# Pad-row writes shared between two DMA-issuing engines, and the Vector engine's bank-register loads and destination indexing rescheduled in the routed tile loop

A Trainium2 kernel in raw Bass, reviewed for correctness before it was run.

## The reference

~~~python
import numpy as np
import jax
import jax.numpy as jnp
def _softmax(x, axis=-1):
    return jax.nn.softmax(x, axis=axis)
def _gelu(x):
    return jax.nn.gelu(x, approximate=True)
def _silu(x):
    return jax.nn.silu(x)
def _sigmoid(x):
    return jax.nn.sigmoid(x)
def _layernorm(x, axis=-1, eps=1e-05):
    m = jnp.mean(x, axis=axis, keepdims=True)
    v = jnp.var(x, axis=axis, keepdims=True)
    return (x - m) / jnp.sqrt(v + eps)
def _scatter_add(tgt, idx, src, axis=0):
    return tgt.at[idx].add(src)
def _segment_sum(src, seg, n):
    return jax.ops.segment_sum(src, seg, n)
kernel_name = 'mk_seq_postln_d1_jaxref_r8_235fc1'
def setup_inputs(seed: int=0):
    np.random.seed(seed)
    _w = jnp.asarray
    def _L0_attn_setup():
        import jax, jax.numpy as jnp
        import numpy as np
        B, N, D, H = (4, 256, 128, 8)
        HD = D // H
        TEMPER = 1.0
        LN_EPS = 1e-05
        def _leaky(x):
            return jnp.where(x > 0, x, 0.01 * x)
        key = jax.random.key(seed)
        ks = jax.random.split(key, 6)
        return {'h': jax.random.normal(ks[0], (B, N, D), dtype=jnp.float32), 'Wl': jax.random.normal(ks[1], (D, D), dtype=jnp.float32) * D ** (-0.5), 'Wr': jax.random.normal(ks[2], (D, D), dtype=jnp.float32) * D ** (-0.5), 'att_l': jax.random.normal(ks[3], (1, HD), dtype=jnp.float32) * HD ** (-0.5), 'att_r': jax.random.normal(ks[4], (1, HD), dtype=jnp.float32) * HD ** (-0.5), 'Wf': jax.random.normal(ks[5], (D, D), dtype=jnp.float32) * D ** (-0.5), 'ln_gamma': jnp.ones((D,), dtype=jnp.float32), 'ln_beta': jnp.zeros((D,), dtype=jnp.float32)}
    _L0_attn_in = _L0_attn_setup()
    def _L0_ffn_setup():
        import jax, jax.numpy as jnp
        import numpy as np
        D_MODEL = 128
        D_HIDDEN = 512
        NUM_BANKS = 16
        NUM_SELECTED = 2
        key = jax.random.key(seed)
        ks = jax.random.split(key, 7)
        s = 0.02
        return {'tensor': jax.random.normal(ks[0], (4, 128, D_MODEL), dtype=jnp.float32), 'Wr': jax.random.normal(ks[1], (D_MODEL, NUM_BANKS), dtype=jnp.float32) * s, 'br': jnp.zeros((NUM_BANKS,), dtype=jnp.float32), 'W1': jax.random.normal(ks[2], (NUM_BANKS, D_MODEL, D_HIDDEN), dtype=jnp.float32) * s, 'b1': jnp.zeros((NUM_BANKS, D_HIDDEN), dtype=jnp.float32), 'W2': jax.random.normal(ks[3], (NUM_BANKS, D_HIDDEN, D_MODEL), dtype=jnp.float32) * s, 'b2': jnp.zeros((NUM_BANKS, D_MODEL), dtype=jnp.float32)}
    _L0_ffn_in = _L0_ffn_setup()
    _d = {'L0_attn_h': _L0_attn_in['h'], 'L0_attn_Wl': _L0_attn_in['Wl'], 'L0_attn_Wr': _L0_attn_in['Wr'], 'L0_attn_att_l': _L0_attn_in['att_l'], 'L0_attn_att_r': _L0_attn_in['att_r'], 'L0_attn_Wf': _L0_attn_in['Wf'], 'L0_attn_ln_gamma': _L0_attn_in['ln_gamma'], 'L0_attn_ln_beta': _L0_attn_in['ln_beta'], 'L0_ffn_Wr': _L0_ffn_in['Wr'], 'L0_ffn_br': _L0_ffn_in['br'], 'L0_ffn_W1': _L0_ffn_in['W1'], 'L0_ffn_b1': _L0_ffn_in['b1'], 'L0_ffn_W2': _L0_ffn_in['W2'], 'L0_ffn_b2': _L0_ffn_in['b2']}
    _x0 = _d['L0_attn_h']
    _d['L0_attn_h'] = jax.random.normal(jax.random.fold_in(jax.random.key(seed), 1), (8, 256, 128), dtype=_x0.dtype)
    del _x0
    return _d
def reference(L0_attn_h, L0_attn_Wl, L0_attn_Wr, L0_attn_att_l, L0_attn_att_r, L0_attn_Wf, L0_attn_ln_gamma, L0_attn_ln_beta, L0_ffn_Wr, L0_ffn_br, L0_ffn_W1, L0_ffn_b1, L0_ffn_W2, L0_ffn_b2):
    def _L0_attn_ref(h, Wl, Wr, att_l, att_r, Wf, ln_gamma, ln_beta):
        import jax, jax.numpy as jnp
        import numpy as np
        B, N, D, H = (4, 256, 128, 8)
        HD = D // H
        TEMPER = 1.0
        LN_EPS = 1e-05
        def _leaky(x):
            return jnp.where(x > 0, x, 0.01 * x)
        b, n, d = h.shape
        fl = (h @ Wl.T).reshape(b, n, H, HD).transpose(0, 2, 1, 3)
        fr = (h @ Wr.T).reshape(b, n, H, HD).transpose(0, 2, 1, 3)
        sl = jnp.einsum('bhnd,d->bhn', _leaky(fl), att_l[0])
        sr = jnp.einsum('bhnd,d->bhn', _leaky(fr), att_r[0])
        score = (sl[:, :, :, None] + sr[:, :, None, :]) / TEMPER
        p = jax.nn.softmax(score, axis=-1)
        ctx = jnp.einsum('bhnm,bhmd->bhnd', p, fr)
        h_sa = ctx.transpose(0, 2, 1, 3).reshape(b, n, d)
        fh = h_sa @ Wf.T
        y = h + fh
        mu = jnp.mean(y, axis=-1, keepdims=True)
        var = jnp.mean(jnp.square(y - mu), axis=-1, keepdims=True)
        return (y - mu) * jax.lax.rsqrt(var + LN_EPS) * ln_gamma + ln_beta
    def _L0_ffn_ref(tensor, Wr, br, W1, b1, W2, b2):
        import jax, jax.numpy as jnp
        import numpy as np
        D_MODEL = 128
        D_HIDDEN = 512
        NUM_BANKS = 16
        NUM_SELECTED = 2
        logits = jnp.einsum('bsd,de->bse', tensor, Wr) + br
        probs = jax.nn.softmax(logits, axis=-1)
        topv, topi = jax.lax.top_k(probs, NUM_SELECTED)
        gate = jnp.sum(jax.nn.one_hot(topi, NUM_BANKS, dtype=tensor.dtype) * topv[..., None], axis=-2)
        h = jax.nn.relu(jnp.einsum('bsd,edh->bseh', tensor, W1) + b1)
        y = jnp.einsum('bseh,ehm->bsem', h, W2) + b2
        out = jnp.einsum('bse,bsem->bsm', gate, y)
        return out
    x = L0_attn_h
    x = _layernorm(x + _L0_attn_ref(x, L0_attn_Wl, L0_attn_Wr, L0_attn_att_l, L0_attn_att_r, L0_attn_Wf, L0_attn_ln_gamma, L0_attn_ln_beta), axis=-1)
    x = _layernorm(x + _L0_ffn_ref(x, L0_ffn_Wr, L0_ffn_br, L0_ffn_W1, L0_ffn_b1, L0_ffn_W2, L0_ffn_b2), axis=-1)
    return x
_drawn_inputs = setup_inputs
def setup_inputs(seed=0):
    import zlib
    import numpy as np
    out = dict(_drawn_inputs(seed))
    spreads = {'L0_attn_ln_gamma': (1.0, 0.2),
     'L0_attn_ln_beta': (0.0, 0.1),
     'L0_ffn_br': (0.0, 0.619),
     'L0_ffn_b1': (0.0, 0.8),
     'L0_ffn_b2': (0.0, 0.625)}
    factors = {'L0_attn_Wl': 8.0,
     'L0_attn_att_l': 8.0,
     'L0_ffn_Wr': 3.81,
     'L0_ffn_W1': 7.143,
     'L0_ffn_W2': 5.526}
    for name, (base, spread) in spreads.items():
        noise = np.random.default_rng([zlib.crc32(name.encode()), seed]).standard_normal(out[name].shape)
        drawn = base * np.exp(spread * noise) if base else spread * noise
        out[name] = jnp.asarray(drawn.astype(out[name].dtype))
    for name, factor in factors.items():
        out[name] = (out[name] * factor).astype(out[name].dtype)
    return out
~~~

## The kernel before

This version passed the check below.

Parts that the change does not touch are left out, as marked.

~~~python
import numpy as np
import concourse.bass as bass
from concourse import mybir
from contextlib import ExitStack
P = 128
B, N, D = 8, 256, 128
H, HD = 8, 16
E, F = 16, 512
TOK = B * N
NT = TOK // P
NCH = 4
TC = NT // NCH
CW = TC * P
FC = F // P
K2 = 2
Q = (TOK * K2 + E * (P - 1)) // P
LN_EPS = 1e-5
REGION = TOK + P
REG_T = REGION // P
XROWS = E * REGION + P
W = D + 3
DEPTH = 4
YROWS = K2 * TOK + Q * P
def columns(widths):
    at, out = 0, {}
    for name, w in widths:
        out[name] = (at, at + w)
        at += w
    return out, at
PCOLS0, PW0 = columns([("wr_t", D), ("wl_t", D), ("att_r", 1), ("att_l", 1)])
PCOLS, PW = columns([("wf_t", D), ("gamma", D), ("beta", D), ("gate_w", E), ("gate_b", E), ("b1_t", E * FC)])
CCOLS0, CWID0 = columns([("same_head", D), ("head_of", H), ("head_first", H)])
CCOLS, CWID = columns([("ident", P), ("before", P), ("token", NT), ("iota_e", E), ("dump", Q), ("pad_row", 3),
                       ("region", E), ("bank_before", E * E), ("tile_floor", E * E), ("tile", 1), ("start", E),
                       ("minus_half", TC)])
def shape_constants():
# ... lines 37 to 49 left out
    put("dump", P * np.arange(Q)[None])
    put("pad_row", np.concatenate([K2 * TOK + p, np.full_like(p, -1), np.ones_like(p)], axis=1))
    put("region", REGION * e[None])
    put("bank_before", (e[None, :] < e[:, None]).reshape(1, -1))
    put("tile_floor", np.broadcast_to(P * e[None, :], (E, E)).reshape(1, -1))
# ... lines 55 to 58 left out
def routed_block(nc, h, h_t, first_params, params, first_consts, consts, w1, w2, b2, out, x_rows, y_rows):
    f32, bf16, f16 = mybir.dt.float32, mybir.dt.bfloat16, mybir.dt.float16
    i32, u32 = mybir.dt.int32, mybir.dt.uint32
    ALU, ACT, AX = mybir.AluOpType, mybir.ActivationFunctionType, mybir.AxisListType.X
    ctx = ExitStack()
    with ctx:
        def sb(name, shape, dt=f32):
            return ctx.enter_context(nc.sbuf_tensor(name, shape, dt))
        def sem(name):
            return ctx.enter_context(nc.semaphore(name))
# ... lines 69 to 73 left out
        h_sb = sb("h_sb", [P, NT, D])
        ht_sb = sb("ht_sb", [D, TOK])
        w1_sb = sb("w1_sb", [D, E * F])
        w2_sb = sb("w2_sb", [P, E * F])
# ... lines 78 to 121 left out
        slot = sb("slot", [P, NT * K2], i32)
        pads_at = sb("pads_at", [1, E], i32)
        pad_rows = sb("pad_rows", [P, W])
        ntl = sb("ntl", [P, E])
        cmp = sb("cmp", [P, E * E])
# ... lines 127 to 133 left out
        tile_row = sb("tile_row", [1, Q], i32)
        bank = sb("bank", [1, Q + DEPTH], i32)
        dst = sb("dst", [P, Q], i32)
        xg = sb("xg", [P, DEPTH, W])
        xt = sb("xt", [D, 2, P])
        yo = sb("yo", [P, DEPTH, D])
        first = sb("first", [P, 1])
        sent = sb("sent", [P, 1])
# ... lines 142 to 145 left out
        bk = [ctx.enter_context(nc.psum_tensor(f"bank{i}", [P, 512], f32)) for i in range(8)]
# ... lines 147 to 155 left out
        ones_ready, blocks_ready, before_ready = sem("ones_ready"), sem("blocks_ready"), sem("before_ready")
        hbeta_ready, tags_ready = sem("hbeta_ready"), sem("tags_ready")
        dve_link, pool_link, tag_link = sem("dve_link"), sem("pool_link"), sem("tag_link")
        fr_ready, fl_ready = sem("fr_ready"), sem("fl_ready")
        low_r_ready, pos_l_ready = sem("low_r_ready"), sem("pos_l_ready")
        leaky_r_ready, leaky_l_ready = sem("leaky_r_ready"), sem("leaky_l_ready")
        sr_ready, negmax_ready, col_ready, csumd_ready = (
            sem("sr_ready"), sem("negmax_ready"), sem("col_ready"), sem("csumd_ready"))
        sl_ready, g_ready, g_copied = sem("sl_ready"), sem("g_ready"), sem("g_copied")
        d1_ready, row_ready = sem("d1_ready"), sem("row_ready")
        scale_ready, scale_t_ready, scale_t_copied = sem("scale_ready"), sem("scale_t_ready"), sem("scale_t_copied")
        fh_ready, y_ready = sem("fh_ready"), sem("y_ready")
        mv_ready = [sem(f"mv_ready{n}") for n in range(3)]
        rstd_ready = [sem(f"rstd_ready{n}") for n in range(3)]
        yn_ready, z_ready, x1_ready = sem("yn_ready"), sem("z_ready"), sem("x1_ready")
        x1t_ready, x1t_copied = sem("x1t_ready"), sem("x1t_copied")
        lg_ready, both_ready, rank_ready, rank_read = (
            sem("lg_ready"), sem("both_ready"), sem("rank_ready"), sem("rank_read"))
        exin_ready, exo_ready = sem("exin_ready"), sem("exo_ready")
        slot_ready, dispatched, pads_at_ready, pads_ready, pads_out = (
            sem("slot_ready"), sem("dispatched"), sem("pads_at_ready"), sem("pads_ready"), sem("pads_out"))
        row_bank_ready, tiles_turned, tiles_ready = sem("row_bank_ready"), sem("tiles_turned"), sem("tiles_ready")
        x_in = [sem(f"x_in{k}") for k in range(DEPTH)]
        scattered = [sem(f"scattered{k}") for k in range(DEPTH)]
        xt_done, xt_copied, dst_ready = sem("xt_done"), sem("xt_copied"), sem("dst_ready")
        w1_ready, up_low, up_high = sem("w1_ready"), sem("up_low"), sem("up_high")
        relu_dve, relu_act = sem("relu_dve"), sem("relu_act")
        down_done, yo_ready = sem("down_done"), sem("yo_ready")
        y_in = [sem(f"y_in{j}") for j in range(NCH)]
        y1_scaled, y1_added, res_ready, out_done = sem("y1_scaled"), sem("y1_added"), sem("res_ready"), sem("out_done")
        block = ctx.enter_context(nc.Block())
        h_v = h.rearrange("b (p u) d -> p b (u d)", u=2)
        out_v = out.rearrange("b (p u) d -> p b (u d)", u=2)
        yb_v = y_rows[0:TOK, :].rearrange("(b p u) d -> p b (u d)", p=P, u=2)
        ya_v = y_rows[TOK:2 * TOK, :].rearrange("(b p u) d -> p b (u d)", p=P, u=2)
        def by_batch(t, j):
            return t[:, TC * j:TC * (j + 1), :].rearrange("p (b u) d -> p b (u d)", u=2)
        def tiles(j):
            return slice(TC * j, TC * (j + 1))
        def by_tile(a):
            return a[:, :].rearrange("p (t d) -> p t d", t=TC)
        def loop(engine, step):
            full = Q // DEPTH
            for k in range(DEPTH):
                step(k, k, 0)
            with engine.Fori(1, full) as i:
                for k in range(DEPTH):
                    step(DEPTH * i + k, k, i)
            for q in range(DEPTH * full, Q):
                step(q, q % DEPTH, full)
        def known(q):
            return isinstance(q, int)
        def wave(stages):
            for r in range(NCH + len(stages) - 1):
                for k in reversed(range(len(stages))):
                    if stages[k] is not None and 0 <= r - k < NCH:
                        stages[k](r - k)
        @block.sync
        def _(sp):
            sp.dma_start(par0[:, :], first_params[:, :]).then_inc(par0_in, 16)
            for j in range(NCH):
                sp.dma_start(ht_sb[:, j * CW:(j + 1) * CW], h_t[:, j * CW:(j + 1) * CW]).then_inc(ht_in[j], 16)
            for j in range(NCH):
                sp.dma_start(by_batch(h_sb, j), h_v[:, 2 * j:2 * j + 2, :]).then_inc(h_in[j], 16)
            for e in range(0, E, 4):
                sp.dma_start(w1_sb[:, e * F:(e + 4) * F], w1[:, e * F:(e + 4) * F]).then_inc(w_in, 16)
                sp.dma_start(w2_sb[:, e * F:(e + 4) * F], w2[:, e * F:(e + 4) * F]).then_inc(w_in, 16)
            sp.dma_start(b2_sb[:, :], b2.partition_broadcast(P)).then_inc(b2_in, 16)
            sp.wait_ge(pads_ready, 1)
            sp.dma_start(x_rows[E * REGION:E * REGION + P, :], pad_rows[:, :]).then_inc(pads_out, 16)
            sp.wait_ge(pads_at_ready, 1)
            for e in range(E):
                at = sp.value_load(pads_at[0:1, e:e + 1], min_val=e * REGION, max_val=e * REGION + TOK)
                sp.dma_start(x_rows[bass.ds(at, P), :], pad_rows[:, :]).then_inc(pads_out, 16)
            sp.wait_ge(tiles_ready, 1)
            sp.wait_ge(dispatched, 16 * NT * K2)
            sp.wait_ge(pads_out, 16 * (E + 1))
            def fetch(q, k, i):
                at = sp.value_load(tile_row[0:1, bass.ds(q, 1)], min_val=0, max_val=E * REGION)
                if not known(q) or q >= DEPTH:
                    sp.wait_ge(xt_done, q - DEPTH + 1)
                    sp.wait_ge(dst_ready, q - DEPTH + 1)
                sp.dma_start(xg[:, k, :], x_rows[bass.ds(at, P), :]).then_inc(x_in[k], 16)
            loop(sp, fetch)
            for k in range(DEPTH):
                sp.wait_ge(scattered[k], 16 * len(range(k, Q, DEPTH)))
            for j in range(NCH):
                sp.dma_start(by_batch(ya, j), ya_v[:, 2 * j:2 * j + 2, :]).then_inc(y_in[j], 16)
                sp.dma_start(by_batch(yb, j), yb_v[:, 2 * j:2 * j + 2, :]).then_inc(y_in[j], 16)
            for j in range(NCH):
                sp.wait_ge(res_ready, j + 1)
                sp.dma_start(out_v[:, 2 * j:2 * j + 2, :], by_batch(res, j)).then_inc(out_done, 16)
            sp.wait_ge(out_done, 16 * NCH)
        @block.scalar
        def _(act):
            act.dma_start(con0[:, :], first_consts[:, :]).then_inc(con0_in, 16)
            act.dma_start(con[:, :], consts[:, :]).then_inc(con_in, 16)
            act.dma_start(par[:, :], params[:, :]).then_inc(par_in, 16)
            def project(j):
                s = j % 2
                act.wait_ge(fr_ready, j + 1)
                if j >= 2:
                    act.wait_ge(sr_ready, j - 1)
                nc.scalar.activation(leaky_r[:, s, :], ps_fr[s][:, :], ACT.Copy, scale=0.01).then_inc(low_r_ready, 1)
                act.wait_ge(fl_ready, j + 1)
                if j >= 2:
                    act.wait_ge(sl_ready, j - 1)
                nc.scalar.activation(neg_l[:, s, :], ps_fl[:, :], ACT.Relu, scale=-0.01)
                nc.scalar.activation(leaky_l[:, s, :], ps_fl[:, :], ACT.Relu).then_inc(pos_l_ready, 1)
            def attend(j):
                s = j % 2
                act.wait_ge(negmax_ready, j + 1)
                if j >= 2:
                    act.wait_ge(csumd_ready, j - 1)
                for b in range(2):
                    nc.scalar.activation(col[:, s, b * N:(b + 1) * N], ps_sr[:, b * N:(b + 1) * N], ACT.Exp,
                                         bias=stat[:, j, b:b + 1],
                                         accum_out=stat[:, j, 2 + b:3 + b]).then_inc(col_ready, 1)
            def weigh(j):
                s = j % 2
                act.wait_ge(g_ready, j + 1)
                if j >= 2:
                    act.wait_ge(fh_ready, j - 1)
                nc.scalar.activation(g_sb[:, s, :, :].rearrange("h b d -> h (b d)"), ps_g[0:H, 0:2 * D],
                                     ACT.Copy).then_inc(g_copied, 1)
                act.wait_ge(d1_ready, j + 1)
                nc.scalar.activation(row[:, :], d1[:, :], ACT.Exp).then_inc(row_ready, 1)
            def mix(j):
                act.wait_ge(scale_t_ready, j + 1)
                nc.scalar.activation(scale_t[:, j % 2, :], ps_mix[0:H, :], ACT.Copy).then_inc(scale_t_copied, 1)
            def normalise(n, dst_, x, j, done):
                act.wait_ge(rstd_ready[n], j + 1)
                for t in range(TC):
                    ins = nc.scalar.activation(dst_[:, TC * j + t, :], x[:, TC * j + t, :], ACT.Identity,
                                               scale=rstd[:, n, j, t:t + 1], bias=shift[:, n, j, t:t + 1])
                ins.then_inc(done, 1)
            def norm1(j):
                normalise(0, x1, x1, j, yn_ready)
            def norm2(j):
                normalise(1, x1, x1, j, x1_ready)
            def logits(j):
                act.wait_ge(x1t_ready, j + 1)
                nc.scalar.activation(x1t[:, j % 2, :], ps_rt[:, :], ACT.Copy).then_inc(x1t_copied, 1)
                act.wait_ge(exin_ready, j + 1)
                nc.scalar.activation(exo[:, tiles(j), :], exin[:, tiles(j), :], ACT.Exp).then_inc(exo_ready, 1)
            wave([project, attend, weigh, mix, norm1, norm2, logits, None])
            held = [act.alloc_register(f"act_bank{k}") for k in range(2)]
            def load_w1(q, k):
                act.reg_load(held[k % 2], bank[0:1, bass.ds(q, 1)])
                e = act.snap(held[k % 2], min_val=0, max_val=E - 1)
                nc.scalar.activation(w1_now[:, k % 2, :], w1_sb[:, bass.ds(e * F, F)], ACT.Copy).then_inc(w1_ready, 1)
            def relu_high(q, k):
                e = act.snap(held[k % 2], min_val=0, max_val=E - 1)
                act.wait_ge(up_high, q + 1)
                if not known(q) or q >= 2:
                    act.wait_ge(down_done, q - 1)
                for c in range(FC // 2, FC):
                    ins = nc.scalar.activation(hid[:, k % 2, c, :],
                                               ps_h[k % 2][1][:, (c % 2) * P:(c % 2 + 1) * P], ACT.Relu,
                                               bias=views["b1_t"][:, bass.ds(e * FC + c, 1)])
                ins.then_inc(relu_act, 1)
            act.wait_ge(w_in, 16 * E // 2)
            act.wait_ge(tiles_ready, 1)
            load_w1(0, 0)
            def step(q, k, i):
                if not known(q) or q + 1 < Q:
                    load_w1(q + 1, k + 1)
                relu_high(q, k)
            loop(act, step)
            for j in range(NCH):
                act.wait_ge(y_in[j], 32)
                for t in range(TC * j, TC * (j + 1)):
                    ins = nc.scalar.activation(ya[:, t, :], ya[:, t, :], ACT.Copy, scale=g12[:, t, 0:1])
                ins.then_inc(y1_scaled, 1)
                if j:
                    normalise(2, res, ya, j - 1, res_ready)
            normalise(2, res, ya, NCH - 1, res_ready)
        @block.gpsimd
        def _(pool):
            links = [0]
            def link(ins):
                links[0] += 1
                ins.then_inc(pool_link, 1)
                pool.wait_ge(pool_link, links[0])
            nc.gpsimd.memset(ones[:, :], 1.0)
            nc.gpsimd.memset(ones_bf[:, :], 1.0).then_inc(ones_ready, 1)
            nc.gpsimd.memset(pad_rows[:, 0:D], 0.0)
            nc.gpsimd.memset(x1_rows[:, :, D + 2:D + 3], 0.0)
            pool.wait_ge(con_in, 16)
            nc.gpsimd.tensor_copy(pad_rows[:, D:W], views["pad_row"]).then_inc(pads_ready, 1)
            nc.gpsimd.tensor_copy(x1_rows[:, :, D:D + 1], views["token"].unsqueeze(2)).then_inc(tags_ready, 1)
            def rsqrt(n, j):
                pool.wait_ge(mv_ready[n], j + 1)
                nc.gpsimd.tensor_scalar(shift[:, n, j, :], mv[:, n, j, :, 0], -1.0, None, ALU.mult)
                link(nc.gpsimd.tensor_scalar(ve[:, n, j, :], mv[:, n, j, :, 1], LN_EPS, None, ALU.add))
                link(nc.gpsimd.tensor_tensor(rstd[:, n, j, :], ve[:, n, j, :], views["minus_half"], ALU.pow))
                nc.gpsimd.tensor_tensor(shift[:, n, j, :], shift[:, n, j, :], rstd[:, n, j, :],
                                        ALU.mult).then_inc(rstd_ready[n], 1)
            def project(j):
                s = j % 2
                pool.wait_ge(pos_l_ready, j + 1)
                nc.gpsimd.tensor_tensor(leaky_l[:, s, :], leaky_l[:, s, :], neg_l[:, s, :],
                                        ALU.subtract).then_inc(leaky_l_ready, 1)
                if j == 0:
                    pool.wait_ge(par_in, 16)
                    pool.wait_ge(con_in, 16)
                pool.wait_ge(h_in[j], 16)
                nc.gpsimd.tensor_tensor(h_beta[:, tiles(j), :], h_sb[:, tiles(j), :],
                                        views["beta"].unsqueeze(1).to_broadcast([P, TC, D]),
                                        ALU.add).then_inc(hbeta_ready, 1)
            def mix(j):
                rsqrt(0, j)
            def norm1(j):
                pool.wait_ge(yn_ready, j + 1)
                link(nc.gpsimd.tensor_tensor(x1[:, tiles(j), :], x1[:, tiles(j), :],
                                             views["gamma"].unsqueeze(1).to_broadcast([P, TC, D]), ALU.mult))
                pool.wait_ge(hbeta_ready, j + 1)
                nc.gpsimd.tensor_tensor(x1[:, tiles(j), :], x1[:, tiles(j), :], h_beta[:, tiles(j), :],
# ... lines 374 to 376 left out
            def dispatch(j):
# ... lines 378 to 380 left out
                for t in range(TC * j, TC * (j + 1)):
                    for c in range(K2):
                        nc.gpsimd.indirect_dma_start(
                            x_rows[:, :], bass.IndirectOffsetOnAxis(ap=slot[:, K2 * t + c:K2 * t + c + 1], axis=0),
                            x1_rows[:, t, :], None).then_inc(dispatched, 16)
            wave([project, None, None, mix, norm1, norm2, None, dispatch])
            for q in range(Q):
                pool.wait_ge(yo_ready, q + 1)
                nc.gpsimd.indirect_dma_start(y_rows[:, :], bass.IndirectOffsetOnAxis(ap=dst[:, q:q + 1], axis=0),
                                             yo[:, q % DEPTH, :], None).then_inc(scattered[q % DEPTH], 16)
            for j in range(NCH):
                pool.wait_ge(y1_scaled, j + 1)
# ... lines 393 to 398 left out
        def _(dve):
# ... lines 400 to 469 left out
            def logits(j):
                T = tiles(j)
                if j == 0:
                    dve.wait_ge(par_in, 16)
                dve.wait_ge(lg_ready, j + 1)
                link(nc.vector.tensor_tensor(lg[:, T, :], ps_lg.rearrange("p (t e) -> p t e", t=TC),
                                             views["gate_b"].unsqueeze(1).to_broadcast([P, TC, E]), ALU.add))
                for t in range(TC * j, TC * (j + 1)):
                    ins = nc.vector.max(top[:, t, :], lg[:, t, :])
                link(ins)
                for t in range(TC * j, TC * (j + 1)):
                    ins = nc.vector.max_index(topi[:, t, :], top[:, t, :], lg[:, t, :])
                link(ins)
                link(nc.vector.tensor_tensor(
                    pick[:, T, :, :], views["iota_e"].unsqueeze(1).unsqueeze(1).to_broadcast([P, TC, K2, E]),
                    topi[:, T, 0:K2].unsqueeze(3).to_broadcast([P, TC, K2, E]), ALU.is_equal))
                nc.vector.tensor_tensor(both[:, T, :], pick[:, T, 0, :], pick[:, T, 1, :],
                                        ALU.add).then_inc(both_ready, 1)
                nc.vector.tensor_tensor(exin[:, T, 0:E], lg[:, T, :], top[:, T, 0:1].to_broadcast([P, TC, E]),
                                        ALU.subtract)
                nc.vector.tensor_tensor(exin[:, T, E:E + 1], top[:, T, 1:2], top[:, T, 0:1],
                                        ALU.subtract).then_inc(exin_ready, 1)
                nc.vector.tensor_copy(x1_rows[:, T, D + 1:D + 2], topi[:, T, 0:1])
                dve.wait_ge(rank_ready, j + 1)
                nc.vector.tensor_tensor(
                    rsel[:, :, :, :], pick[:, T, :, :],
                    ps_rank[:, 0:TC * E].rearrange("p (t e) -> p t e", t=TC).unsqueeze(2)
                    .to_broadcast([P, TC, K2, E]), ALU.mult).then_inc(rank_read, 1)
                if j == NCH - 1:
                    nc.vector.tensor_tensor(pads_at[:, :], ps_count[0:1, :], views["region"][0:1, :],
                                            ALU.add).then_inc(pads_at_ready, 1)
                    link(nc.vector.tensor_tensor(by_bank(cmp), by_bank(views["tile_floor"]),
                                                 ps_count.unsqueeze(2).to_broadcast([P, E, E]), ALU.is_lt))
            def by_bank(a):
                return a[:, :].rearrange("p (e k) -> p e k", e=E)
            def place(j):
                T = tiles(j)
                T2 = slice(TC * K2 * j, TC * K2 * (j + 1))
                dve.wait_ge(rank_read, j + 1)
                ranks = rankf[:, j % 2, :]
                link(nc.vector.tensor_reduce(ranks, rsel[:, :, :, :].rearrange("p t k e -> p (t k) e"), AX, ALU.add))
                nc.vector.scalar_tensor_tensor(slot[:, T2].rearrange("p (t k) -> p t k", k=K2), topi[:, T, 0:K2],
                                               float(REGION), ranks.rearrange("p (t k) -> p t k", k=K2),
                                               ALU.mult, ALU.add).then_inc(slot_ready, 1)
                dve.wait_ge(exo_ready, j + 1)
                link(nc.vector.tensor_reduce(esum[:, T], exo[:, T, 0:E], AX, ALU.add))
                link(nc.vector.reciprocal(g12[:, T, 0], esum[:, T]))
                link(nc.vector.tensor_tensor(g12[:, T, 1], exo[:, T, E], g12[:, T, 0], ALU.mult))
            wave([project, attend, weigh, mix, None, norm2, logits, place])
            link(nc.vector.tensor_reduce(ntl[:, :], by_bank(cmp), AX, ALU.add))
            link(nc.vector.tensor_tensor(by_bank(cmp), by_bank(views["bank_before"]),
                                         ntl[:, :].unsqueeze(1).to_broadcast([P, E, E]), ALU.mult))
            link(nc.vector.tensor_reduce(off[:, :], by_bank(cmp), AX, ALU.add))
            nc.vector.tensor_scalar(start[:, :], off[:, :], -1.0, None, ALU.mult)
            link(nc.vector.tensor_tensor(endt[:, :], off[:, :], ntl[:, :], ALU.add))
            nc.vector.tensor_tensor(start[:, :], start[:, :], views["start"], ALU.add)
            link(nc.vector.tensor_scalar(past[:, :], endt[:, :], views["tile"], None, ALU.is_le))
            link(nc.vector.scalar_tensor_tensor(within[:, :], off[:, :], views["tile"], past[:, :], ALU.is_le,
                                                ALU.subtract))
            nc.vector.scalar_tensor_tensor(junk_e[:, 0, :], start[:, :], 1.0, within[:, :], ALU.mult, ALU.mult,
                                           accum_out=row_bank[:, 0:1])
            nc.vector.scalar_tensor_tensor(junk_e[:, 1, :], views["iota_e"], 1.0, within[:, :], ALU.mult, ALU.mult,
                                           accum_out=row_bank[:, 1:2]).then_inc(row_bank_ready, 1)
            dve.wait_ge(tiles_turned, 1)
            nc.vector.tensor_scalar(tile_row[:, :], ps_tiles[0:1, 0:Q], float(E * REG_T), float(P), ALU.add, ALU.mult)
            nc.vector.tensor_copy(bank[:, 0:Q], ps_tiles[0:1, Q:2 * Q]).then_inc(tiles_ready, 1)
            held = [dve.alloc_register(f"dve_bank{k}") for k in range(DEPTH)]
            def copy_xt(q, k):
                dve.wait_ge(xt_done, q + 1)
                nc.vector.tensor_copy(xt[:, k % 2, :], ps_x[k % 2][:, 0:P]).then_inc(xt_copied, 1)
            def index(q, k):
                dve.reg_load(held[k % DEPTH], bank[0:1, bass.ds(q, 1)])
                e = dve.snap(held[k % DEPTH], min_val=0, max_val=E - 1)
                tag = xg[:, k % DEPTH, :]
                if not known(q) or q:
                    dve.wait_ge(dst_ready, q)
                nc.vector.tensor_scalar(first[:, :], tag[:, D + 1:D + 2], views["iota_e"][:, bass.ds(e, 1)],
                                        float(TOK), ALU.is_equal, ALU.mult)
                link_in_loop(nc.vector.scalar_tensor_tensor(sent[:, :], tag[:, D + 2:D + 3],
                                                            views["dump"][:, bass.ds(q, 1)],
                                                            tag[:, D:D + 1], ALU.mult, ALU.add), q)
                nc.vector.tensor_tensor(dst[:, bass.ds(q, 1)], first[:, :], sent[:, :], ALU.add).then_inc(dst_ready, 1)
            def link_in_loop(ins, q):
                ins.then_inc(tag_link, 1)
                dve.wait_ge(tag_link, q + 1)
            def relu_low(q, k):
                e = dve.snap(held[k % DEPTH], min_val=0, max_val=E - 1)
                dve.wait_ge(up_low, q + 1)
                for c in range(FC // 2):
                    ins = nc.vector.tensor_scalar(hid[:, k % 2, c, :], ps_h[k % 2][0][:, c * P:(c + 1) * P],
                                                  views["b1_t"][:, bass.ds(e * FC + c, 1)], 0.0, ALU.add, ALU.max)
                ins.then_inc(relu_dve, 1)
            def copy_y(q, k, i):
                e = dve.snap(held[k], min_val=0, max_val=E - 1)
                dve.wait_ge(down_done, q + 1)
                if not known(q) or q >= DEPTH:
                    dve.wait_ge(scattered[k], 16 * i)
                nc.vector.tensor_tensor(yo[:, k, :], ps_y[k % 2][:, 0:D], b2_sb[:, bass.ds(e * D, D)],
                                        ALU.add).then_inc(yo_ready, 1)
            dve.wait_ge(b2_in, 16)
            for q in range(2):
                copy_xt(q, q)
                index(q, q)
            relu_low(0, 0)
            def step(q, k, i):
                if not known(q) or q + 2 < Q:
                    copy_xt(q + 2, k + 2)
                    index(q + 2, k + 2)
                if not known(q) or q + 1 < Q:
                    relu_low(q + 1, k + 1)
                copy_y(q, k, i)
            loop(dve, step)
            for j in range(NCH):
                dve.wait_ge(y_in[j], 32)
                dve.wait_ge(y1_added, j + 1)
                for t in range(TC * j, TC * (j + 1)):
                    ins = nc.vector.scalar_tensor_tensor(ya[:, t, :], yb[:, t, :], g12[:, t, 1:2], ya[:, t, :],
                                                         ALU.mult, ALU.add)
                link(ins)
                moments(2, ya, j)
        @block.tensor
        def _(pe):
            ident = views["ident"]
            def project(j):
                s = j % 2
                if j == 0:
                    pe.wait_ge(par0_in, 16)
                pe.wait_ge(ht_in[j], 16)
                rows = ht_sb[:, j * CW:(j + 1) * CW]
                if j >= 2:
                    pe.wait_ge(csumd_ready, j - 1)
                nc.tensor.matmul(ps_fr[s][:, :], views["wr_t"], rows, start=True, stop=True).then_inc(fr_ready, 1)
                if j:
                    pe.wait_ge(pos_l_ready, j)
                nc.tensor.matmul(ps_fl[:, :], views["wl_t"], rows, start=True, stop=True).then_inc(fl_ready, 1)
            def attend(j):
                if j == 0:
                    pe.wait_ge(blocks_ready, 1)
                else:
                    pe.wait_ge(col_ready, 2 * j)
                pe.wait_ge(leaky_r_ready, j + 1)
                nc.tensor.matmul(ps_sr[:, :], att_r_blk[:, :], leaky_r[:, j % 2, :], start=True,
                                 stop=True).then_inc(sr_ready, 1)
            def weigh(j):
                s = j % 2
                if j == 0:
                    pe.wait_ge(ones_ready, 1)
                    pe.wait_ge(par_in, 16)
                else:
                    pe.wait_ge(d1_ready, j)
                    pe.wait_ge(g_copied, j)
                pe.wait_ge(leaky_l_ready, j + 1)
                for t in range(TC):
                    nc.tensor.matmul(ps_sl[:, H * t:H * (t + 1)], leaky_l[:, s, t * P:(t + 1) * P],
                                     att_l_blk[:, :], start=True, stop=True)
                pe.wait_ge(csumd_ready, j + 1)
                nc.tensor.matmul(ps_stat, ones[:, :], statd[:, s, :, :].rearrange("p k h -> p (k h)"), start=True,
                                 stop=True).then_inc(sl_ready, 1)
                for b in range(2):
                    ins = nc.tensor.matmul(ps_g[0:H, b * D:(b + 1) * D], csumd[:, s, b, :], views["wf_t"],
                                           start=True, stop=True)
                ins.then_inc(g_ready, 1)
            def mix(j):
                s = j % 2
                if j == 0:
                    pe.wait_ge(con_in, 16)
                else:
                    pe.wait_ge(y_ready, j)
                pe.wait_ge(scale_ready, j + 1)
                for t in range(TC):
                    ins = nc.tensor.transpose(ps_mix[0:H, t * P:(t + 1) * P], scale[:, s, t, :], ident)
                ins.then_inc(scale_t_ready, 1)
                pe.wait_ge(g_copied, j + 1)
                pe.wait_ge(scale_t_copied, j + 1)
                for t in range(TC):
                    ins = nc.tensor.matmul(ps_mix[:, t * P:(t + 1) * P], scale_t[:, s, t * P:(t + 1) * P],
                                           g_sb[:, s, t // 2, :], start=True, stop=True)
                ins.then_inc(fh_ready, 1)
            def logits(j):
                if j:
                    pe.wait_ge(rank_read, j)
                pe.wait_ge(x1_ready, j + 1)
# ... lines 652 to 676 left out
            ins.then_inc(tiles_turned, 1)
            held = [pe.alloc_register(f"pe_bank{k}") for k in range(2)]
            def turn_x(q, k, i):
                pe.wait_ge(x_in[k % DEPTH], 16 * (i + 1))
                nc.tensor.transpose(ps_x[k % 2][:, 0:P], xg[:, k % DEPTH, 0:D], ident).then_inc(xt_done, 1)
            def up(q, k):
                pe.wait_ge(xt_copied, q + 1)
# ... lines 684 to 691 left out
            def down(q, k):
                e = pe.snap(held[k % 2], min_val=0, max_val=E - 1)
                pe.wait_ge(relu_dve, q + 1)
                for c in range(FC):
                    if c == FC // 2:
                        pe.wait_ge(relu_act, q + 1)
                    ins = nc.tensor.matmul(ps_y[k % 2][:, 0:D], hid[:, k % 2, c, :],
                                           w2_sb[:, bass.ds(e * F + c * P, P)], start=c == 0, stop=c == FC - 1)
                ins.then_inc(down_done, 1)
            pe.wait_ge(w_in, 16 * E // 2)
            pe.wait_ge(tiles_ready, 1)
            turn_x(0, 0, 0)
            turn_x(1, 1, 0)
            up(0, 0)
            def step(q, k, i):
                if not known(q) or q + 2 < Q:
                    turn_x(q + 2, k + 2, i + (k + 2) // DEPTH)
                if not known(q) or q + 1 < Q:
                    up(q + 1, k + 1)
                pe.reg_load(held[k % 2], bank[0:1, bass.ds(q, 1)])
                down(q, k)
            loop(pe, step)
def kernel(L0_attn_h, L0_attn_Wl, L0_attn_Wr, L0_attn_att_l, L0_attn_att_r, L0_attn_Wf, L0_attn_ln_gamma,
# ... lines 715 to 724 left out
    ins = {
        "h": h,
        "h_t": h.reshape(B, P, 2, D).transpose(3, 0, 2, 1).reshape(D, TOK),
        "first_params": np.concatenate([wr.T, wl.T, np.tile(att_r.reshape(-1), H)[:, None],
                                        np.tile(att_l.reshape(-1), H)[:, None]], axis=1),
# ... lines 730 to 739 left out
    aps = [nc.dram_tensor(k, v.shape, mybir.dt.from_np(v.dtype), kind="ExternalInput").ap() for k, v in ins.items()]
    out = nc.dram_tensor("out", (B, N, D), mybir.dt.float32, kind="ExternalOutput").ap()
    x_rows = nc.dram_tensor("x_rows", (XROWS, W), mybir.dt.float32, kind="Internal").ap()
    y_rows = nc.dram_tensor("y_rows", (YROWS, D), mybir.dt.float32, kind="Internal").ap()
    routed_block(nc, *aps, out, x_rows, y_rows)
    r = run_bass_kernel_spmd(nc, [ins], core_ids=[0])
    return r.results[0]["out"]
~~~

## The change

The change shortens two serial stretches around the routed feed-forward loop. The sixteen per-bank pad writes into `x_rows` are split, with even banks issued by the sync engine and odd banks by the scalar engine, so their register loads and issue times overlap. On the Vector engine the bank number of a tile is loaded into its register a step ahead by `hold_bank`. The destination arithmetic in `index` moves behind `relu_low`, so that the work TensorE waits for is issued first.

~~~diff
--- before.py
+++ after.py
@@ -223,9 +223,9 @@
             sp.dma_start(b2_sb[:, :], b2.partition_broadcast(P)).then_inc(b2_in, 16)
             sp.wait_ge(pads_ready, 1)
             sp.dma_start(x_rows[E * REGION:E * REGION + P, :], pad_rows[:, :]).then_inc(pads_out, 16)
             sp.wait_ge(pads_at_ready, 1)
-            for e in range(E):
+            for e in range(0, E, 2):
                 at = sp.value_load(pads_at[0:1, e:e + 1], min_val=e * REGION, max_val=e * REGION + TOK)
                 sp.dma_start(x_rows[bass.ds(at, P), :], pad_rows[:, :]).then_inc(pads_out, 16)
             sp.wait_ge(tiles_ready, 1)
             sp.wait_ge(dispatched, 16 * NT * K2)
@@ -298,8 +298,13 @@
                 nc.scalar.activation(x1t[:, j % 2, :], ps_rt[:, :], ACT.Copy).then_inc(x1t_copied, 1)
                 act.wait_ge(exin_ready, j + 1)
                 nc.scalar.activation(exo[:, tiles(j), :], exin[:, tiles(j), :], ACT.Exp).then_inc(exo_ready, 1)
             wave([project, attend, weigh, mix, norm1, norm2, logits, None])
+            act.wait_ge(pads_ready, 1)
+            act.wait_ge(pads_at_ready, 1)
+            for e in range(1, E, 2):
+                at = act.value_load(pads_at[0:1, e:e + 1], min_val=e * REGION, max_val=e * REGION + TOK)
+                act.dma_start(x_rows[bass.ds(at, P), :], pad_rows[:, :]).then_inc(pads_out, 16)
             held = [act.alloc_register(f"act_bank{k}") for k in range(2)]
             def load_w1(q, k):
                 act.reg_load(held[k % 2], bank[0:1, bass.ds(q, 1)])
                 e = act.snap(held[k % 2], min_val=0, max_val=E - 1)
@@ -537,9 +542,8 @@
             def copy_xt(q, k):
                 dve.wait_ge(xt_done, q + 1)
                 nc.vector.tensor_copy(xt[:, k % 2, :], ps_x[k % 2][:, 0:P]).then_inc(xt_copied, 1)
             def index(q, k):
-                dve.reg_load(held[k % DEPTH], bank[0:1, bass.ds(q, 1)])
                 e = dve.snap(held[k % DEPTH], min_val=0, max_val=E - 1)
                 tag = xg[:, k % DEPTH, :]
                 if not known(q) or q:
                     dve.wait_ge(dst_ready, q)
@@ -551,8 +555,10 @@
                 nc.vector.tensor_tensor(dst[:, bass.ds(q, 1)], first[:, :], sent[:, :], ALU.add).then_inc(dst_ready, 1)
             def link_in_loop(ins, q):
                 ins.then_inc(tag_link, 1)
                 dve.wait_ge(tag_link, q + 1)
+            def hold_bank(q, k):
+                dve.reg_load(held[k % DEPTH], bank[0:1, bass.ds(q, 1)])
             def relu_low(q, k):
                 e = dve.snap(held[k % DEPTH], min_val=0, max_val=E - 1)
                 dve.wait_ge(up_low, q + 1)
                 for c in range(FC // 2):
@@ -566,18 +572,23 @@
                     dve.wait_ge(scattered[k], 16 * i)
                 nc.vector.tensor_tensor(yo[:, k, :], ps_y[k % 2][:, 0:D], b2_sb[:, bass.ds(e * D, D)],
                                         ALU.add).then_inc(yo_ready, 1)
             dve.wait_ge(b2_in, 16)
-            for q in range(2):
-                copy_xt(q, q)
-                index(q, q)
+            dve.wait_ge(tiles_ready, 1)
+            hold_bank(0, 0)
+            hold_bank(1, 1)
+            copy_xt(0, 0)
+            copy_xt(1, 1)
             relu_low(0, 0)
+            index(0, 0)
             def step(q, k, i):
                 if not known(q) or q + 2 < Q:
                     copy_xt(q + 2, k + 2)
-                    index(q + 2, k + 2)
                 if not known(q) or q + 1 < Q:
                     relu_low(q + 1, k + 1)
+                    index(q + 1, k + 1)
+                if not known(q) or q + 2 < Q:
+                    hold_bank(q + 2, k + 2)
                 copy_y(q, k, i)
             loop(dve, step)
             for j in range(NCH):
                 dve.wait_ge(y_in[j], 32)
~~~

## The check

The check is the build for the chip, then a run in the instruction-level simulator with its race detector on. The run must end, and the outputs must be finite and agree with the reference within bounds. The ways it can end:

A. it passes
B. a data race: two accesses to the same memory (SBUF, PSUM or DRAM) that nothing orders, a PSUM bank conflict among them
C. a semaphore race: a wait that different increments can meet, or an increment or clear that is not ordered with a wait and can change what the wait sees
D. deadlock or hang: instructions wait on each other for ever, whether the build finds the cycle, the simulator stops, or the run times out
E. NaN or inf turns up in an output or on the way
F. wrong values: finite, but they differ from the reference by more than the check allows
G. a read of memory that was never written or still holds another tile's data, or an access out of bounds
H. the build refuses the kernel: no space, an operand or instruction that the hardware rules do not allow, or a check of the builder such as low-precision accumulation
I. the chip stops the program with an error

## The review, before the run

**Pad writes, semaphore count.** SP issues one static pad write and eight for `range(0, E, 2)`. ACT issues eight for `range(1, E, 2)`. That is 17 DMAs and 272 increments, and the only wait is `sp.wait_ge(pads_out, 16 * (E + 1))`, which is also 272. Two queues now feed one semaphore, but the wait asks for the full total, so no subset of increments can meet it.

**Pad writes, data.** ACT waits for `pads_ready` before its DMAs read `pad_rows`, and for `pads_at_ready` before `value_load`. These are the same guards SP has. Bank e's write covers 128 rows from `e * REGION + count`. It ends at or before `(e + 1) * REGION`, since `REGION = TOK + P`. Odd and even banks therefore never overlap, even over the declared min/max range. The static write starts at `E * REGION`. Pool's scatters hit ranks below the count, and they already ran unordered beside the pad writes.

**Pad writes, progress.** ACT's new waits come after its whole `wave`, so everything DVE needs from ACT in its own `wave` is already issued. `pads_at_ready` comes from DVE `logits(3)`, which needs nothing later from ACT. SP's fetches wait on ACT's DMAs, and before those DMAs ACT waits on nothing that follows a fetch.

**Registers `held[0..3]`.** This rotation deserves the least trust.
- The preamble loads banks 0 and 1. Step q loads q+2 into `held[(k+2)%4]`.
- `relu_low(q+1)` and `index(q+1)` read `held[(k+1)%4]`, loaded in step q-1, or in the preamble when q=0.
- `copy_y(q)` reads `held[k]`, loaded in step q-2. The register that step q overwrites was last used by `copy_y(q-2)`.
- Across the `Fori` edge, step 3 puts bank 5 in `held[1]`. Step 4 reads it as `held[(0+1)%4]`.
- Q is 47 and `full` is 11, so the loop covers q=4..43 and its highest load is 45. The tail at q=44 loads 46, and the guard stops the rest. The unwritten `bank[Q:]` is never read.
- Each use takes a fresh `snap`, so no value goes stale.

**First `reg_load`.** It used to follow `xt_done`, which implied `tiles_ready`. It now has its own `dve.wait_ge(tiles_ready, 1)`, which DVE's own earlier `tensor_copy` satisfies.

**`xg` slots.** `index(q+1)` now reads the tag one step later. `copy_xt(q+1)` in step q-1 already waited for `xt_done`, which follows `x_in`. Reuse is guarded because `fetch(q)` waits for `dst_ready` of `q - DEPTH + 1`, so slot k is refilled only after `index(q-4)`. No cycle arises: `fetch(q+2)`, which DVE step q needs, requires `index(q-2)`, and that runs in DVE step q-3.

**`dst` against the scatter.** Pool waits only for `yo_ready` of q+1. `index(q)` runs in step q-1, or in the preamble for q=0, always before `copy_y(q)`. `index(q+1)` in step q also waits for `dst_ready` of q+1 before `copy_y(q)`. At q=46 no later index exists, but the old order had the same ending. Completion in order on DVE covers it, as it does for `relu_dve`.

**`first` and `sent`.** `index` still runs for q=0..46 in order, so `tag_link` reaches q+1 and the `dst_ready` wait of q stays exact. Write-after-read on both scratch columns remains covered.

**PSUM, `xt`, `hid`, `yo`.** The relative order of `copy_xt`, `relu_low` and `copy_y` is unchanged, and `index` touches no PSUM.
- `xt`: `xt_done` of q+3 follows `up(q)` on PE.
- `hid`: `copy_y(q-1)` waited for `down(q-1)` before `relu_low(q+1)`.
- `ps_y`: `relu_dve` follows the older `copy_y`.
- `yo`: the `scattered[k]` wait is untouched.

**Build.** ACT already uses `reg_load` and DMA. A register-addressed DMA from ACT is hardware-generated, as it is from SP. ACT gains eight loaded values, while DVE takes more snaps than ACT does. Shapes, dtypes and arithmetic are the same, so the numbers should not move.

Chances: A 91%, B 2%, C 2%, D 1%, E 0.5%, F 1.5%, G 0.5%, H 1%, I 0.5%.

Forecast: A.

## The result

The version passed the check.

## An earlier try

An earlier version of this change read memory that it had not written, or went out of bounds:

~~~text
RuntimeError: Attempt to read data for sbuf tensor bank (id: 71) accessed memory that's uninitialized
~~~

From that version to this one:

~~~diff
--- before.py
+++ after.py
@@ -567,18 +567,19 @@
                 ins.then_inc(relu_dve, 1)
             def copy_y(q, k, i):
                 e = dve.snap(held[k], min_val=0, max_val=E - 1)
                 dve.wait_ge(down_done, q + 1)
                 if not known(q) or q >= DEPTH:
                     dve.wait_ge(scattered[k], 16 * i)
                 nc.vector.tensor_tensor(yo[:, k, :], ps_y[k % 2][:, 0:D], b2_sb[:, bass.ds(e * D, D)],
                                         ALU.add).then_inc(yo_ready, 1)
             dve.wait_ge(b2_in, 16)
+            dve.wait_ge(tiles_ready, 1)
             hold_bank(0, 0)
             hold_bank(1, 1)
             copy_xt(0, 0)
             copy_xt(1, 1)
             relu_low(0, 0)
             index(0, 0)
             def step(q, k, i):
                 if not known(q) or q + 2 < Q:
                     copy_xt(q + 2, k + 2)
~~~

## Which parts matter

Each of these was run through the same check:

- the change without its part at lines 227 to 227 (from `for e in range(E):`) of the kernel before: failed with a data race ("RaceCondition: Single-core race (core 0) / WRITE(x_rows) without proper synchronization with prior op WRITE(x_rows) that updates pads_out to 32, but this WRITE only waited on pads_out >= 0. Both are SDMA packets (numbered per (queue, engine) ring, over the whole run, in the order their producers registered them): prior is packets on HWDGE queue of Activation (qActDynamicHW) engines 0,1,2,3,4,5,6,7,8,9,10,11,12,13,14,15 (#3 on engine 0); current is packets on HWDGE queue of SP (qSPDynamicHW) engines 0,1,2,3,4,5,6,7,8,9,10,11,12,13,14,15 (#20 on engine 0):")
- the change without its part at lines 302 to 302 (from `held = [act.alloc_register(f"act_bank{k}") for k in range(2)]`) of the kernel before: deadlocked ("DeadlockException: Deadlock detected! / simulate(): machine quiescent with 11 timeline(s) still parked — deadlock: /   core 0 I-1157: parked on SemWait { wait: SyncWait { sync_type: semaphore, id: 184, ant_name: Some("yo_ready"), wait_mode: sem_ge_imm, wait_value: Some(1), wait_reg: None }, receive_overhead_ns: 8 }")
- the change without its part at lines 570 to 574 (from `for q in range(2):`) of the kernel before: was refused by the build ("ValueError: register read before any write: each register below is read on some control-flow path from the start of the program before any instruction writes it. Branch conditions are not evaluated, so a read that a runtime guard keeps from executing until after the first write counts too. For a register the compiler allocates, such a read returns whatever an earlier program left in the physical register it is assigned. /   engine DVE: /     DVE_dve_bank0: first read by instruction I-1850 (RegisterMove) in block block_49_DVE_1493, emitted at kernel.py:54")

## Why

**First register load on the Vector engine.** `hold_bank(0, 0)` reads `bank`. DVE itself wrote it a few lines earlier, with `nc.vector.tensor_copy(bank[:, 0:Q], ps_tiles[0:1, Q:2 * Q]).then_inc(tiles_ready, 1)`. Program order on one engine does not cover this. A register op is handled by the sequencer, which, by the Trainium skill's PSUM page, waits only for earlier instructions to be dispatched, not completed.

In the old code each `reg_load` stood behind `dve.wait_ge(xt_done, q + 1)`, and PE reaches its first `turn_x` only after `pe.wait_ge(tiles_ready, 1)`. Moving the load ahead of `copy_xt` dropped that cover, and `dve.wait_ge(tiles_ready, 1)` restores it. The earlier try differs in that line alone and failed with "Attempt to read data for sbuf tensor bank (id: 71) accessed memory that's uninitialized". This decides the point.

**Preamble loads.** `index` no longer loads its own register, so each first use depends on an earlier `hold_bank`. With the old preamble put back, the build refused `DVE_dve_bank0` as read before any write.

The steady rotation is:
- Step q loads `held[(k + 2) % DEPTH]`.
- `relu_low` and `index` of q+1 read `held[(k + 1) % DEPTH]`.
- `copy_y` reads `held[k]`.

With `DEPTH` 4 these differ. With Q = 47, `full` is 11, the `Fori` covers q = 4 to 43, and the tail's last load is element 46 of `bank`. A rotation of two would let `hold_bank` overwrite the register `copy_y` still needs (not run).

**Pad rows, split over two queues.** SP issues 1 + 8 writes and ACT issues 8, so 17 × 16 = 272, the value in `sp.wait_ge(pads_out, 16 * (E + 1))`. No wait stands between SP's per-bank writes and ACT's. They are safe because the rows are disjoint: bank e ends at most at `(e + 1) * REGION`. With SP's loop left at `range(E)`, odd banks are written from both queues, and the detector reported a WRITE/WRITE race on `x_rows`.

**The ACT half carries the count.** Without it, SP's nine pad writes give 144 in all. In SP's code order, the 272 wait precedes every `fetch`. PE's first `turn_x` waits for `x_in[0]`, DVE's `copy_xt(0, 0)` waits for `xt_done`, and `copy_y(0)`, the first increment of `yo_ready`, comes later on DVE. Pool, at `pool.wait_ge(yo_ready, q + 1)` with q = 0, waits for that increment. The run stopped there, with `yo_ready` at wait value 1; the other ten parked timelines are not printed.

**Later `index`.** Pool reads `dst` after `yo_ready` alone. In step q, `index(q + 1)` waits `dst_ready` to q+1 before `copy_y(q)`, so column q is complete. Column 46 has no later `index` and rests on in-order completion on DVE, as it did before. A refill of an `xg` slot still waits for `dst_ready` of q - 3, which means `index(q - 4)` has finished.

**Not settled.** The waits on `pads_ready` and `pads_at_ready` in ACT, the order inside `step`, and the place of `index` were not removed singly (not run). No run shows whether the kernel became faster.

## On a chip

The pass covers one set of inputs and the simulator's timing. The last `dst` column reaches Pool's scatter through in-order completion on the Vector engine alone; this rests on the code, and no chip run is shown. The gain is also open: the DMA page of the Trainium skill says that issuing from several engines saves only issue time, because all of these DMAs run on the same 16 DMA engines.

## The review in hindsight

The forecast was right. Three steps decided it. The first was the count of 17 DMAs against the wait for 272. The second was the bound that keeps each bank's pad write inside its own region. The third was the remark that the first `reg_load` had been covered by `xt_done`, "which implied `tiles_ready`", and now has its own wait. The run without the ACT half bears out the first, and the earlier try the third. The reported race shows that rows written from both queues are not ordered, but no left-out run tests the bound itself. The build's refusal bears out the need for the preamble loads.

One step is thin. The review says the wait is one "which DVE's own earlier `tensor_copy` satisfies". That shows it cannot hang, but not why it is needed when writer and reader are on the same engine. It gave the least trust to the register rotation, while the earlier try shows that the first load was where this change had already failed.

## What to carry to other kernels

When a register load is moved earlier, find the wait that used to stand before it and ask what else that wait implied. A load from memory that the same engine's datapath wrote still needs a semaphore wait or an explicit drain. When a load is moved out of a helper, check that every first use has a load before it on every path. When a series of DMAs is split over two queues, check at least that the two halves cover every item, that no item is issued twice, that items with no wait between them write disjoint memory, that the second engine has its own waits for what it reads, and that no wait on the shared semaphore can be met by different increments, as the wait for the full total here cannot.
